# A change to a kernel

A Trainium2 kernel in raw Bass. Each change is traced through the code before it is run; then its result is given, and at the end why.

## The inputs

From the reference program:

~~~python
kernel_name = 'mk_flamingo_gated_d1_seqx_r8_a2ba96'
~~~

The reference program's inputs, by name, type and shape:

~~~text
x: float32 [4, 256, 256]
ctx_1024: float32 [4, 256, 128]
fside_BxSx2_0: float32 [4, 256, 2]
g_xattn: float32 [1]
g_ffn: float32 [1]
L0_xattn_Wq: float32 [256, 256]
L0_xattn_Wkv: float32 [128, 512]
L0_xattn_Wout: float32 [256, 256]
L0_xattn_bout: float32 [256]
L0_ffn_sw1: float32 [2, 256, 176]
L0_ffn_sb1: float32 [2, 176]
L0_ffn_sw2: float32 [2, 176, 256]
L0_ffn_sb2: float32 [2, 256]
L0_ffn_rw1: float32 [32, 256, 176]
L0_ffn_rb1: float32 [32, 176]
L0_ffn_rw2: float32 [32, 176, 256]
L0_ffn_rb2: float32 [32, 256]
L0_ffn_router_w: float32 [256, 32]
L0_ffn_router_b: float32 [32]
~~~

## The kernel

This version passes the check below. Parts that the changes do not touch are left out, as marked.

~~~python
from contextlib import ExitStack
import numpy as np
import concourse.bass as bass
from concourse import mybir
ALU = mybir.AluOpType
ACT = mybir.ActivationFunctionType
AX = mybir.AxisListType
F32 = mybir.dt.float32
F32R = mybir.dt.float32r
BF16 = mybir.dt.bfloat16
P = 128
WARM_UP, WARM_START, WARM_FILL = 7, 11, 6
BANK = 512
def gated_cross_attention_moe(
    nc, x, ctx, pos, g_xattn, g_ffn, wq, wkv, wout, bout,
    sw1, sb1, sw2, sb2, rw1, rb1, rw2, rb2, router_w, router_b, out,
):
    B, N, D = x.shape
    C = ctx.shape[2]
    HD = 8
    H = D // HD
    NT = B * N // P
    TB = N // P
    KD = D // P
    GH = 4
    HR = P // GH
    NG = H // GH
    GROUPS = B * NG
    PAIRS = GROUPS // 2
    SLOT = HR // 2
    TOK = B * N
    HALF = TOK // 2
    SCALE = float(1.0 / np.sqrt(np.float32(HD)))
    EPS = 1e-5
    NS, _, HID = sw1.shape
    NE = rw1.shape[0]
    TOPK = 6
    UNUSED, TAKEN = float(np.float32(-3.0e38)), float(np.float32(3.0e38))
    RT = NE * HID // P
    assert RT * P == NE * HID and HALF == BANK and C == P and NS * HID % P + NE == P
    SFULL, SREST = divmod(NS * HID, P)
    SHT = SFULL + 1
    TILES = SHT + RT
    RING, AHEAD = 5, 2
    SB_ROW = RT
    R_MAX = 3 * HD
    with ExitStack() as keep:
        def sb(name, shape, dt=F32, where=keep):
            return where.enter_context(nc.sbuf_tensor(name, shape, dt))
        def sem(name):
            return keep.enter_context(nc.semaphore(name))
# ... lines 52 to 78 left out
        def sa(name, shape, dt=F32):
            return sb(name, shape, dt, early)
# ... lines 81 to 96 left out
        QK = [sa(f"QK{i}", [P, 2, N], F32R) for i in range(RING)]
        QT = [sa(f"QT{i}", [P, N], F32R) for i in range(2)]
# ... lines 99 to 113 left out
        G = [sb(f"G{i}", [P, TOK]) for i in range(3)]
# ... lines 115 to 130 left out
        gd = nc.dram_tensor("gates_by_expert", [NE, TOK], F32, kind="Internal").ap()
        yT = xT32
        res = attn
        psum = keep.enter_context(nc.psum_tensor("psum", [P, 8, BANK], F32))
# ... lines 135 to 150 left out
        q_mm, kv_mm, rot_ok, qkv_read, hi_ok, lo_ok, v_ok = (
            sem(n) for n in ("q_mm", "kv_mm", "rot_ok", "qkv_read", "hi_ok", "lo_ok", "v_ok"))
        t_mm, t_ok, s_mm, s_max, mhi_ok, m_ok, t2_mm, q2_ok, st_mm, exp_ok, pv_mm, o_ok, ot_mm, rd_ok, norm_ok = (
            sem(n) for n in ("t_mm", "t_ok", "s_mm", "s_max", "mhi_ok", "m_ok", "t2_mm", "q2_ok",
                             "st_mm", "exp_ok", "pv_mm", "o_ok", "ot_mm", "rd_ok", "norm_ok"))
        aT_mm, aT_ok, pj_mm, xn2_ok, x2T_mm, x2T_ok, rt_mm, lg_ok, pj_ok, xb_ok = (
# ... lines 157 to 170 left out
        A_KV = [psum[:, 2:4, :], psum[:, 4:6, :]]
        S_BANK, ST_BANK, O_BANK, T_BANK, T2_BANK = banks[0:3], banks[3:5], banks[5], banks[6], banks[7]
        C_AT = [T_BANK] * (B - 1) + [T2_BANK]
        C_PJ = [[T_BANK, T_BANK] for b in range(B - 1)] + [[T2_BANK, T_BANK]]
        C_XT, C_RTT, C_RT = [banks[2], banks[3], banks[4], T_BANK], banks[1], banks[2]
        Y_BANK = banks[0:4]
        H_BANK, GT_BANK = banks[4:8], banks[6:8]
        E_BANK = banks[4:8]
        ATTN_STEPS = [NG * (b + 1) + 5 for b in range(B - 1)]
        PROJ_STEPS = {NG * (b + 1) + 7 + 2 * t: (b, t) for b in range(B - 1) for t in range(TB)}
        SB, STB = len(S_BANK), len(ST_BANK)
        OUT_BANK = T2_BANK[:, N:2 * N]
        LAST_ST = {GROUPS - 2: [ST_BANK[0], ST_BANK[1], S_BANK[0], S_BANK[1]],
                   GROUPS - 1: [S_BANK[2], ST_BANK[0], ST_BANK[1], S_BANK[0]]}
        def st_bank(g, n):
            return LAST_ST[g][n] if g in LAST_ST else ST_BANK[n % STB]
        xf = x.rearrange("b (t p) d -> p (b t) d", p=P)
        of = out.rearrange("b (t p) d -> p (b t) d", p=P)
        def rows_to_partitions(v, n):
            return v.partition_broadcast(n)
# ... lines 191 to 194 left out
            def load_rows(b):
                sp.dma_start(x_sb[:, TB * b:TB * b + TB, :], xf[:, TB * b:TB * b + TB, :]).then_inc(x_ld[b], 16)
            def load_context(b):
                sp.dma_start(ctx_sb[:, TB * b:TB * b + TB, :], cf[:, TB * b:TB * b + TB, :]).then_inc(ctx_ld[b], 16)
# ... lines 199 to 233 left out
            def load_first(c, k):
                e0, e1 = c * NE // 2, (c + 1) * NE // 2
                sp.dma_start(w1d[:, k, e0:e1, :], w1v[:, k, e0:e1, :]).then_inc(w_ld[c], 16)
            def load_second(c, k):
                t0, t1 = (c * KD + k) * RT // (2 * KD), (c * KD + k + 1) * RT // (2 * KD)
                sp.dma_start(w2[:, t0:t1, :], w2v[:, t0:t1, :]).then_inc(w_ld[c], 16)
            def load_weights(c):
                for k in range(KD):
                    load_first(c, k)
                for k in range(KD):
                    load_second(c, k)
# ... lines 245 to 271 left out
        def _(pool):
            steps = [0]
            def then(ins):
                steps[0] += 1
                ins.then_inc(pool_step, 1)
                pool.wait_ge(pool_step, steps[0])
# ... lines 278 to 286 left out
            def inverse_root(n, tiles):
                pool.wait_ge(var_ok, n)
                pool.tensor_tensor(rough[:, tiles], veps[:, tiles], halves[:, tiles], ALU.pow).then_inc(root_ok, 1)
# ... lines 290 to 305 left out
            def residual_with_bias(n):
                if n == 0:
                    pool.wait_ge(act_step, 2)
                    pool.wait_ge(out_w_ld, 64)
                    then(pool.tensor_scalar(bout_sb[:, :], bout_sb[:, :], gx[:, 0:1], None, ALU.mult))
                    pool.wait_ge(xn_ok, NT)
                pool.tensor_tensor(x_sb[:, n, :], x_sb[:, n, :], bout_sb[:, :], ALU.add).then_inc(xb_ok, 1)
            def maxima(g):
                b, n = g // NG, g % NG
                dst = Qx[:, TB * b:TB * b + TB, GH * n:GH * n + GH, :]
                pool.wait_ge(s_max, 4 * g + 4)
                pool.tensor_copy(dst[:, :, :, R_MAX], nmax[g % 2][:, :, :]).then_inc(mhi_ok, 1)
                pool.wait_ge(mhi_ok, g + 1)
                pool.tensor_tensor(dst[:, :, :, R_MAX + 1], nmax[g % 2][:, :, :], dst[:, :, :, R_MAX],
                                   ALU.subtract).then_inc(m_ok, 1)
            def shared_high(t):
                if t == 0:
                    pool.wait_ge(ws_ld, 16 * (KD + 3))
                rows = P if t < SFULL else SREST
                pool.tensor_copy(w1h[t][:, :, 0:rows], w1s[:, :, P * t:P * t + rows]).then_inc(ws_hi, 1)
                pool.tensor_copy(w2h[t][:, :], w2s[:, t, :]).then_inc(ws_hi, 1)
            def shared_low_first(t):
                rows = P if t < SFULL else SREST
                pool.wait_ge(ws_hi, 2 * t + 1)
                pool.tensor_tensor(w1l[t][:, :, 0:rows], w1s[:, :, P * t:P * t + rows], w1h[t][:, :, 0:rows],
                                   ALU.subtract).then_inc(ws_ok, 1)
            def shared_low_second(t):
                pool.wait_ge(ws_hi, 2 * t + 2)
                pool.tensor_tensor(w2l[t][:, :], w2s[:, t, :], w2h[t][:, :], ALU.subtract).then_inc(ws_ok, 1)
            for g in range(GROUPS):
# ... lines 336 to 338 left out
                t, part = (g - NT) // 3, (g - NT) % 3
                if 0 <= t < SHT and part == 0:
                    shared_high(t)
                if 0 <= t < SHT and part == 1:
                    shared_low_first(t)
                if 0 <= t < SHT and part == 2:
                    shared_low_second(t)
            def shared_low_part(u):
                t, half = u // 2, u % 2
                rows = P if t < SFULL else SREST
                cols = slice(half * HALF, (half + 1) * HALF)
                pool.wait_ge(hh_ok, u + 1)
                pool.tensor_tensor(hl[t % 2][0:rows, cols], hr[half][0:rows, :], hh[t % 2][0:rows, cols],
                                   ALU.subtract).then_inc(hl_ok, 1)
# ... lines 353 to 385 left out
        def _(act):
            act.dma_start(pos_sb[:, :, :], pos.rearrange("b (t p) a -> p (b t) a", p=P)).then_inc(pos_ld, 16)
            def context(b):
                act.wait_ge(cT_mm, b + 1)
                act.activation(ctxT[:, TB * b:TB * b + TB, :],
                               A_CT[b % 2][:, (b // 2) * TB * P:(b // 2 + 1) * TB * P].rearrange("p (t q) -> p t q", q=P),
                               ACT.Copy).then_inc(cT_ok, 1)
            def normalise_rows(b, dst, done):
                for t in range(TB):
                    n = TB * b + t
                    act.activation(dst[:, t, :], x_sb[:, n, :], ACT.Identity, bias=shift[:, n:n + 1],
                                   scale=rstd[:, n:n + 1]).then_inc(done, 1)
            def evacuate(b):
                act.wait_ge(xT_mm, b + 1)
                act.activation(xnT[:, b], A_XT[b % 2].rearrange("p (t k q) -> p t k q", t=TB, k=KD), ACT.Copy).then_inc(xT_ok, 1)
# ... lines 401 to 404 left out
            def read_values(b):
                act.wait_ge(kv_mm, TB * (b + 1))
                for second in range(2):
                    act.activation(Vpairs[:, TB * b:TB * b + TB, :, second, :, SLOT * second:SLOT * second + HD],
                                   A_KV[b % 2][:, :, D:2 * D].rearrange("p t (m s h d) -> p t m s h d", s=2, h=GH, d=HD)[:, :, :, second],
                                   ACT.Copy).then_inc(v_ok, 1)
            def evacuate_t(i):
                act.wait_ge(t_mm, i + 1)
                act.activation(QK[i % RING][:, :, :], T_BANK[:, :].rearrange("p (a n) -> p a n", a=2), ACT.Copy).then_inc(t_ok, 1)
            def high_parts(b):
                rows = slice(TB * b, TB * b + TB)
                q32, k32 = (qk32[b % 2][:, n].rearrange("p t (h d) -> p t h d", d=HD) for n in range(2))
                act.wait_ge(rot_ok, 2 * b + 1)
                act.activation(Kx[:, rows, :, 0:HD], k32, ACT.Copy).then_inc(hi_ok, 1)
                act.activation(Kx[:, rows, :, HD:2 * HD], k32, ACT.Copy)
                act.wait_ge(rot_ok, 2 * b + 2)
                act.activation(Qx[:, rows, :, 0:HD], q32, ACT.Copy).then_inc(hi_ok, 1)
                act.activation(Qx[:, rows, :, 2 * HD:3 * HD], q32, ACT.Copy).then_inc(qkv_read, 1)
# ... lines 423 to 447 left out
            def exponentials(g, n):
                act.wait_ge(st_mm, 4 * g + n + 1)
                if n == 0 and g >= 2:
                    act.wait_ge(pv_mm, g - 1)
                act.activation(probs[g % 2][:, :, n, :],
                               st_bank(g, n)[:, :].rearrange("p (t q) -> p t q", t=TB),
                               ACT.Exp, scale=SCALE).then_inc(exp_ok, 1)
            def queries_with_max(g):
                act.wait_ge(t2_mm, g + 1)
                act.activation(QT[g % 2][:, :], T2_BANK[:, 0:N], ACT.Copy).then_inc(q2_ok, 1)
            def outputs_copied(p):
                act.wait_ge(pv_mm, 2 * p + 2)
                act.activation(oT[p % 2][:, :], O_BANK[:, 0:N], ACT.Copy).then_inc(o_ok, 1)
            def step(i):
# ... lines 462 to 464 left out
                if 0 <= late:
                    exponentials(late, 2)
                    exponentials(late, 3)
                if i >= 5 and i % 2:
                    outputs_copied((i - 5) // 2)
                if i + AHEAD < GROUPS:
# ... lines 471 to 476 left out
            def transposed_attention(b):
                act.wait_ge(aT_mm, b + 1)
                if b >= 2:
                    act.wait_ge(pj_mm, TB * (b - 1))
                act.activation(attnT[b % 2], C_AT[b].rearrange("p (t k q) -> p t k q", t=TB, k=KD), ACT.Copy).then_inc(aT_ok, 1)
# ... lines 482 to 497 left out
            def shared_relu(u):
                t, half = u // 2, u % 2
                rows = P if t < SFULL else SREST
                act.wait_ge(h_mm, u + 1)
                if t == 1:
                    act.wait_ge(hl_ok, u - 1)
                if t == 2:
                    act.wait_ge(hl2_ok, u - 3)
                act.activation(hr[half][0:rows, :], H_BANK[half][0:rows, :], ACT.Relu,
                               bias=b1half[0:rows, t:t + 1], scale=1.0 / NS).then_inc(relu_ok, 1)
            def shared_high_part(u):
                t, half = u // 2, u % 2
                if t >= 2:
                    act.wait_ge(y_mm, t - 1)
                act.wait_ge(relu_ok, u + 1)
                if t == SFULL:
                    act.wait_ge(gTf_ok[half], 1)
                act.activation(hh[t % 2][:, half * HALF:(half + 1) * HALF], hr[half][:, :],
                               ACT.Copy).then_inc(hh_ok, 1)
            def second_rows(b):
                act.wait_ge(x2T_mm, b + 1)
                cols = slice(TB * b * P, TB * (b + 1) * P)
                act.activation(xT32[:, :, cols].rearrange("p k (t q) -> p k t q", t=TB),
                               C_XT[b].rearrange("p (t k q) -> p k t q", t=TB, k=KD), ACT.Copy).then_inc(x2T_ok, 1)
            def second_rows_high(b):
                cols = slice(TB * b * P, TB * (b + 1) * P)
                act.wait_ge(x2T_ok, b + 1)
                act.activation(xTh[:, :, cols], xT32[:, :, cols], ACT.Copy).then_inc(xh_ok[b // (B // 2)], 1)
# ... lines 526 to 552 left out
                        cols = slice(half * HALF, (half + 1) * HALF)
                        act.wait_ge(hu_ok, it * 4 + (2 * j + half + 1))
                        act.wait_ge(y_mm, it * 2 + (SHT + j - 1))
                        act.nop().then_inc(act_sync, 1)
                        act.activation(hh[(SHT + j) % 2][:, cols], hu[2 * j + half][:, :], ACT.Relu).then_inc(rhh_ok, 1)
            for half in range(2):
                act.wait_ge(y_done, half + 1)
                act.activation(yT[:, 0, half * HALF:(half + 1) * HALF], Y_BANK[half][:, :], ACT.Identity,
                               bias=b1cols[:, TILES:TILES + 1], scale=1.0).then_inc(yT_ok[half], 1)
        @block.vector
        def _(dve):
            steps = [0]
            def then(ins):
                steps[0] += 1
                ins.then_inc(dve_step, 1)
                dve.wait_ge(dve_step, steps[0])
            TWO_PI = 2 * np.pi
            C1 = float(np.float32(6.28125))
            C2 = float(np.float32(TWO_PI - 6.28125))
            ROUND = float(1.5 * 2 ** 23)
            PI_BELOW = float(np.nextafter(np.float32(np.pi), np.float32(0)))
            FREQ1 = float(np.float32(10000.0) ** np.float32(-0.5))
            dve.memset(Kx[:, :, :, R_MAX:R_MAX + 2].bitcast(F32), 1.0)
            dve.memset(Kx[:, :, :, R_MAX + 2:HR].bitcast(F32), 0.0).then_inc(pads_ok, 1)
            dve.memset(consts[:, 0], 0.0).then_inc(consts_ok, 1)
            for n, value in enumerate((ROUND, -PI_BELOW)):
                dve.memset(consts[:, n + 1], value)
            dve.memset(consts[:, 3, 0:NT], 1.5)
            then(dve.memset(consts[:, 3, NT:2 * NT], EPS))
            dve.wait_ge(consts_ok, 1)
            dve.wait_ge(pos_ld, 16)
            sine = ang[:, 0].rearrange("p (t a f) -> p t a f", a=2, f=2)
            zeros = consts[:, 0].rearrange("p (t a f) -> p t a f", t=NT, a=2)
            both = [consts[:, n].rearrange("p (s t) -> p s t", s=2) for n in range(4)]
            for f, factor in enumerate((1.0, FREQ1)):
                ins = dve.scalar_tensor_tensor(out=sine[:, :, :, f], in0=pos_sb[:, :, :], scalar=factor,
                                               in1=zeros[:, :, :, f], op0=ALU.mult, op1=ALU.add)
            then(ins)
            then(dve.scalar_tensor_tensor(out=ang[:, 1], in0=ang[:, 0], scalar=float(np.pi / 2), in1=both[0][:, 0],
                                          op0=ALU.add, op1=ALU.add))
            then(dve.scalar_tensor_tensor(out=turns[:, :, :], in0=ang[:, :, :], scalar=float(1 / TWO_PI), in1=both[1],
                                          op0=ALU.mult, op1=ALU.add))
            then(dve.tensor_tensor(turns[:, :, :], turns[:, :, :], both[1], ALU.subtract))
            then(dve.scalar_tensor_tensor(out=ang[:, :, :], in0=turns[:, :, :], scalar=-C1, in1=ang[:, :, :],
                                          op0=ALU.mult, op1=ALU.add))
            then(dve.scalar_tensor_tensor(out=ang[:, :, :], in0=turns[:, :, :], scalar=-C2, in1=ang[:, :, :],
                                          op0=ALU.mult, op1=ALU.add))
            dve.scalar_tensor_tensor(out=ang[:, :, :], in0=ang[:, :, :], scalar=PI_BELOW, in1=both[2],
                                     op0=ALU.min, op1=ALU.max).then_inc(ang_ok, 1)
            def statistics(first, n):
                for t in range(first, first + n):
                    ins = dve.bn_stats(stats[:, t, :], x_sb[:, t, :])
                return ins
            roots = [0]
            def variances(first, n):
                rows = slice(first, first + n)
                for t in range(first, first + n):
                    ins = dve.bn_aggr(mv[:, t, :], stats[:, t, :])
                then(ins)
                dve.tensor_tensor(veps[:, rows], mv[:, rows, 1], consts[:, 3, NT:NT + n], ALU.add).then_inc(var_ok, 1)
            def inverse_deviations(first, n):
                rows = slice(first, first + n)
                roots[0] += 1
                dve.wait_ge(root_ok, roots[0])
                then(dve.tensor_tensor(newton[:, rows], rough[:, rows], rough[:, rows], ALU.mult))
                then(dve.tensor_tensor(newton[:, rows], newton[:, rows], veps[:, rows], ALU.mult))
                then(dve.scalar_tensor_tensor(out=newton[:, rows], in0=newton[:, rows], scalar=-0.5,
                                              in1=consts[:, 3, 0:n], op0=ALU.mult, op1=ALU.add))
                then(dve.tensor_tensor(rstd[:, rows], rough[:, rows], newton[:, rows], ALU.mult))
            def row_variances(first, n):
                for t in range(first, first + n, TB):
                    dve.wait_ge(x_ld[t // TB], 16)
                    ins = statistics(t, TB)
                then(ins)
                variances(first, n)
            def row_scales(first, n):
                rows = slice(first, first + n)
                inverse_deviations(first, n)
                dve.scalar_tensor_tensor(out=shift[:, rows], in0=mv[:, rows, 0], scalar=-1.0, in1=rstd[:, rows],
                                         op0=ALU.mult, op1=ALU.mult).then_inc(rstd_ok, 1)
            def normalise_rows(b, dst, done):
                for t in range(TB):
                    n = TB * b + t
                    dve.tensor_scalar(dst[:, t, :], x_sb[:, n, :], mv[:, n, 0:1], rstd[:, n:n + 1],
                                      ALU.subtract, ALU.mult).then_inc(done, 1)
            def multiply_turns(b, n, psum):
                rows = slice(TB * b, TB * b + TB)
                c8, s8 = (v[:, rows].rearrange("p t f c -> p t (f c)").unsqueeze(2).to_broadcast([P, TB, H, 8])
                          for v in (cos8, sin8))
                src = psum.rearrange("p t (h d) -> p t h d", d=HD)
                if b >= 2:
                    dve.wait_ge(rot_ok, 2 * (b - 1))
                for part, factor in enumerate((c8, s8)):
                    ins = dve.tensor_tensor(turned[b % 2][:, n, part].rearrange("p t (h d) -> p t h d", d=HD),
                                            src, factor, ALU.mult)
                ins.then_inc(turn_mul, 1)
            def add_turns(b, n):
                pairs = [v.rearrange("p t (m c) -> p (t m) c", c=2)
                         for v in (turned[b % 2][:, n, 0], turned[b % 2][:, n, 1], qk32[b % 2][:, n])]
                dve.wait_ge(turn_mul, 2 * b + 2 - n)
                if b >= 2:
                    dve.wait_ge(qkv_read, b - 1)
                    dve.wait_ge(lo_ok, 2 * (b - 1))
                dve.tensor_tensor(pairs[2][:, :, 0], pairs[0][:, :, 0], pairs[1][:, :, 1], ALU.add)
                dve.tensor_tensor(pairs[2][:, :, 1], pairs[0][:, :, 1], pairs[1][:, :, 0], ALU.add).then_inc(rot_ok, 1)
            row_variances(0, TB)
            row_variances(TB, TB)
            row_scales(0, TB)
            row_scales(TB, TB)
            dve.wait_ge(trig_ok, 1)
            f4 = consts[:, 0, 0:4 * NT].rearrange("p (t f) -> p t f", f=4)
            dve.tensor_tensor(cos8[:, :, :, :], trig[:, 1].unsqueeze(3).to_broadcast([P, NT, 4, 2]),
                              f4.unsqueeze(3).to_broadcast([P, NT, 4, 2]), ALU.add)
            dve.tensor_tensor(sin8[:, :, :, 0], trig[:, 0], f4, ALU.add)
            then(dve.tensor_tensor(sin8[:, :, :, 1], f4, trig[:, 0], ALU.subtract))
            for b in range(B):
                dve.wait_ge(v_ok, TB * (b + 1))
                multiply_turns(b, 1, A_KV[b % 2][:, :, 0:D])
                if b == 0:
                    row_variances(2 * TB, 2 * TB)
                    add_turns(b, 1)
                dve.wait_ge(q_mm, b + 1)
                multiply_turns(b, 0, A_Q[b % 2].rearrange("p (t n) -> p t n", t=TB))
                if b == 0:
                    row_scales(2 * TB, 2 * TB)
                if b:
                    add_turns(b, 1)
                add_turns(b, 0)
                if b == B - 1:
                    dve.wait_ge(b1_mm, 1)
                    dve.tensor_copy(b1cols[:, :], A_B1[:, 0:TILES + KD]).then_inc(b1_ok, 1)
                    dve.tensor_scalar(b1half[:, :], A_B1[:, SB_ROW:TILES], 1.0 / NS, None, ALU.mult).then_inc(b1_ok, 1)
            def row_max(i, n):
                if n == 0 and i >= 2:
                    dve.wait_ge(m_ok, i - 1)
                dve.wait_ge(s_mm, 4 * i + n + 1)
                dve.tensor_reduce(nmax[i % 2][:, :, n],
                                  S_BANK[(4 * i + n) % SB][:, :].rearrange("p (t k) -> p t k", t=TB),
                                  AX.X, ALU.max, negate=True).then_inc(s_max, 1)
            def normalise(p):
                b, g = p // (NG // 2), p % (NG // 2)
                o = OUT_BANK.rearrange("p (t h s c) -> p t s h c", t=TB, s=2, c=SLOT)
                if p >= 2:
                    dve.wait_ge(norm_ok, p - 1)
                dve.wait_ge(ot_mm, p + 1)
                dve.wait_ge(q2_ok, min(2 * p + 6, GROUPS))
                dve.reciprocal(rden[p % 2][:, :, :, :], o[:, :, :, :, HD]).then_inc(rd_ok, 1)
                dve.wait_ge(rd_ok, p + 1)
                for second in range(2):
                    first = GH * HD * (2 * g + second)
                    dst = attn[:, TB * b:TB * b + TB, first:first + GH * HD].rearrange("p t (h d) -> p t h d", d=HD)
                    ins = dve.tensor_tensor(dst, o[:, :, second, :, 0:HD],
                                            rden[p % 2][:, :, second].unsqueeze(3).to_broadcast([P, TB, GH, HD]), ALU.mult)
                ins.then_inc(norm_ok, 1)
            def residual(b, t):
                n = TB * b + t
                if n == 0:
                    dve.wait_ge(act_step, 2)
                    dve.wait_ge(xb_ok, NT)
                dve.wait_ge(pj_mm, n + 1)
                dve.scalar_tensor_tensor(out=x_sb[:, n, :], in0=C_PJ[b][t][:, t * D:(t + 1) * D],
                                         scalar=gx[:, 0:1], in1=x_sb[:, n, :],
                                         op0=ALU.mult, op1=ALU.add).then_inc(pj_ok, 1)
            for i in range(GROUPS + 4):
                if i >= 7 and i % 2:
                    normalise((i - 7) // 2)
                if i - 1 in PROJ_STEPS:
                    residual(*PROJ_STEPS[i - 1])
                if i < GROUPS:
                    row_max(i, 0)
                    row_max(i, 1)
                    row_max(i, 2)
                    row_max(i, 3)
                if i - 1 in PROJ_STEPS:
                    b, t = PROJ_STEPS[i - 1]
                    dve.wait_ge(pj_ok, TB * b + t + 1)
                    then(statistics(TB * b + t, 1))
                if i == GROUPS + 2:
                    variances(0, NT - TB)
            normalise(PAIRS - 1)
            inverse_deviations(0, NT - TB)
            for b in range(B - 1):
                normalise_rows(b, xn2[:, b], xn2_ok)
            for t in range(TB):
                residual(B - 1, t)
            dve.wait_ge(pj_ok, NT)
            then(statistics(NT - TB, TB))
            variances(NT - TB, TB)
            inverse_deviations(NT - TB, TB)
            normalise_rows(B - 1, xn2[:, B - 1], xn2_ok)
            cols = slice(TB * P, 2 * TB * P)
            dve.wait_ge(xh_ok[0], 2)
            dve.tensor_tensor(xTl[:, :, cols], xT32[:, :, cols], xTh[:, :, cols], ALU.subtract).then_inc(xl_ok[0], 1)
            dve.memset(lg[:, :, NE:], UNUSED)
            dve.wait_ge(rt_mm, 1)
            for t in range(TB):
                dve.tensor_tensor(lg[:, :, 0:NE].rearrange("p (b t) e -> p b t e", t=TB)[:, :, t],
                                  C_RT[:, t * P:(t + 1) * P].rearrange("p (b e) -> p b e", b=B),
                                  rtb_sb[:, :].unsqueeze(1).to_broadcast([P, B, NE]), ALU.add).then_inc(lg_ok, 1)
            def per_expert(v):
                return v.unsqueeze(2).to_broadcast([P, NT, NE])
            dve.wait_ge(lg_ok, TB)
            for t in range(NT):
                ins = dve.max(top8[:, t, :], lg[:, t, 0:NE])
            then(ins)
            dve.tensor_tensor(ex[:, :, :], lg[:, :, 0:NE], per_expert(top8[:, :, 0]), ALU.subtract).then_inc(sub_ok, 1)
            then(dve.memset(top8[:, :, TOPK:8], UNUSED))
            for t in range(NT):
                ins = dve.match_replace(rest[:, t, :], top8[:, t, :], lg[:, t, :], TAKEN)
            then(ins)
            dve.wait_ge(pexp_ok, 1)
            then(dve.scalar_tensor_tensor(out=sel[:, :, :], in0=rest[:, :, 0:NE], scalar=TAKEN, in1=ex[:, :, :],
                                          op0=ALU.is_equal, op1=ALU.mult))
            then(dve.tensor_reduce(red[:, 0], sel[:, :, :], AX.X, ALU.add))
            then(dve.reciprocal(red[:, 1], red[:, 0]))
            dve.tensor_tensor(gates[:, :, SREST:P], sel[:, :, :], per_expert(red[:, 1]), ALU.mult).then_inc(gates_ok, 1)
            def shared_low_part(u):
                t, half = u // 2, u % 2
                cols = slice(half * HALF, (half + 1) * HALF)
                dve.wait_ge(hh_ok, u + 1)
                dve.tensor_tensor(hl[t % 2][:, cols], hr[half][:, :], hh[t % 2][:, cols],
                                  ALU.subtract).then_inc(hl2_ok, 1)
            shared_low_part(2)
            shared_low_part(3)
            dve.wait_ge(gT_mm, 2)
            dve.wait_ge(hl2_ok, 2)
            dve.tensor_copy(hr[1][SREST:P, :], GT_BANK[1][SREST:P, :]).then_inc(gTf_ok[1], 1)
            shared_low_part(4)
            shared_low_part(5)
            with dve.Fori(0, RT // len(G)) as it:
                for j in range(len(G)):
                    k = (SHT + j) % 2
                    for half in range(2):
                        cols = slice(half * HALF, (half + 1) * HALF)
                        if half == 0:
                            dve.wait_ge(g_ld[j], it * 32 + 32)
                        dve.wait_ge(h_mm, it * (2 * len(G)) + (2 * (SHT + j) + half + 1))
                        dve.scalar_tensor_tensor(out=hu[2 * (j % 2) + half][:, :], in0=H_BANK[2 * (j % 2) + half],
                                                 scalar=b1cols[:, bass.ds(it * len(G) + j, 1)], in1=G[j][:, cols],
                                                 op0=ALU.add, op1=ALU.mult).then_inc(hu_ok, 1)
                    for half in range(2):
                        cols = slice(half * HALF, (half + 1) * HALF)
                        dve.wait_ge(rhh_ok, it * (2 * len(G)) + (2 * j + half + 1))
                        dve.scalar_tensor_tensor(out=hl[k][:, cols], in0=hu[2 * (j % 2) + half][:, :], scalar=0.0, in1=hh[k][:, cols],
                                                 op0=ALU.max, op1=ALU.subtract).then_inc(rhl_ok, 1)
            def second_half_rows(half):
                dve.wait_ge(y_done, half + 1)
                dve.tensor_scalar(yT[:, 1, half * HALF:(half + 1) * HALF], Y_BANK[2 + half][:, :],
                                  b1cols[:, TILES + 1:TILES + 2], None, ALU.add).then_inc(yT_ok[half], 1)
            second_half_rows(0)
            second_half_rows(1)
            for b in range(B):
                rows = slice(TB * b, TB * b + TB)
                dve.wait_ge(yb_mm, b + 1)
                dve.scalar_tensor_tensor(out=res[:, rows, :], in0=E_BANK[b].rearrange("p (t n) -> p t n", t=TB),
                                         scalar=gf[:, 0:1], in1=x_sb[:, rows, :],
                                         op0=ALU.mult, op1=ALU.add).then_inc(res_ok, 1)
        @block.tensor
        def _(pe):
            pe.wait_ge(ident_ok, 1)
            warmed = [0]
            def keep_warm(n, bank):
                for _ in range(n):
                    ins = pe.matmul(bank[:, 0:P], ident[:, :], ident[:, :], start=True, stop=True)
                ins.then_inc(warm, 1)
                warmed[0] += 1
                pe.wait_ge(warm, warmed[0])
            keep_warm(WARM_UP, A_B1)
            def context_transposed(b):
                pe.wait_ge(ctx_ld[b], 16)
                for t in range(TB):
                    n = ((b // 2) * TB + t) * P
                    ins = pe.transpose(A_CT[b % 2][:, n:n + P], ctx_sb[:, TB * b + t, :], ident[:, :])
                ins.then_inc(cT_mm, 1)
            def transposed_rows(b):
                pe.wait_ge(xn_ok, TB * (b + 1))
                if b >= 2:
                    pe.wait_ge(xT_ok, b - 1)
                for t in range(TB):
                    for k in range(KD):
                        n = (t * KD + k) * P
                        ins = pe.transpose(A_XT[b % 2][:, n:n + P], xn[:, b, t, k * P:(k + 1) * P], ident[:, :])
                ins.then_inc(xT_mm, 1)
            def keys_values(b):
                pe.wait_ge(wkv_ld, 16)
                pe.wait_ge(cT_ok, b + 1)
                if b >= 2:
                    pe.wait_ge(turn_mul, 2 * (b - 2) + 1)
                    pe.wait_ge(v_ok, TB * (b - 1))
                for t in range(TB):
                    pe.matmul(A_KV[b % 2][:, t, :], ctxT[:, TB * b + t, :], wkv_sb[:, :], start=True, stop=True).then_inc(kv_mm, 1)
            def queries(b):
                pe.wait_ge(xT_ok, b + 1)
                pe.wait_ge(cT_ok, B)
                pe.wait_ge(wq_ld, 16)
                if b >= 2:
                    pe.wait_ge(turn_mul, 2 * (b - 1))
                for t in range(TB):
                    for k in range(KD):
                        ins = pe.matmul(A_Q[b % 2][:, t * D:(t + 1) * D], xnT[:, b, t, k, :], wq_sb[:, k, :],
                                        start=(k == 0), stop=(k == KD - 1))
                ins.then_inc(q_mm, 1)
            context_transposed(0)
            context_transposed(1)
            keys_values(0)
            keys_values(1)
            transposed_rows(0)
            pe.wait_ge(cT_ok, 2)
            context_transposed(2)
            context_transposed(3)
            queries(0)
            transposed_rows(1)
            queries(1)
            keys_values(2)
            transposed_rows(2)
            queries(2)
            keys_values(3)
            transposed_rows(3)
            def transposes(i):
                b, g = i // NG, i % NG
                if i == 0:
                    pe.wait_ge(ident_ok, 2)
                if g == 0:
                    pe.wait_ge(qkv_read, b + 1)
                    pe.wait_ge(lo_ok, 2 * (b + 1))
                if i:
                    pe.wait_ge(t_ok, i)
                if i - AHEAD - 1 in ATTN_STEPS:
                    pe.wait_ge(aT_ok, ATTN_STEPS.index(i - AHEAD - 1) + 1)
                if i - AHEAD - 1 in PROJ_STEPS:
                    b_done, t_done = PROJ_STEPS[i - AHEAD - 1]
                    pe.wait_ge(pj_ok, TB * b_done + t_done + 1)
                for a, src in enumerate((Qx, Kx)):
                    for t in range(TB):
                        n = (a * TB + t) * P
                        ins = pe.transpose(T_BANK[:, n:n + P].bitcast(F32R),
                                           src[:, TB * b + t, GH * g:GH * g + GH, :].rearrange("p h r -> p (h r)"),
                                           ident_r[:, :])
                ins.then_inc(t_mm, 1)
            def pairs(*calls):
                for half in range(TB):
                    for call in calls:
                        call(half)
            def score(i, n):
                h = slice(HR * n, HR * n + HR)
                def call(qt):
                    if qt == 0 and n == 0:
                        pe.wait_ge(t_ok, i + 1)
                    if qt == 0 and 4 * i + n >= SB:
                        pe.wait_ge(s_max, 4 * i + n - SB + 1)
                    ins = pe.matmul(S_BANK[(4 * i + n) % SB][:, qt * N:(qt + 1) * N], QK[i % RING][h, 0, qt * P:(qt + 1) * P],
                                    QK[i % RING][h, 1, :], start=True, stop=True)
                    if qt == TB - 1:
                        ins.then_inc(s_mm, 1)
                return call
            def shifted_score(i, n):
                h = slice(HR * n, HR * n + HR)
                def call(kt):
                    if kt == 0 and n == 0:
                        pe.wait_ge(q2_ok, i + 1)
                    if kt == 0 and i < GROUPS - 2 and 4 * i + n >= STB:
                        pe.wait_ge(exp_ok, 4 * i + n - STB + 1)
                    if kt == 0 and i == GROUPS - 2 and n < STB:
                        pe.wait_ge(exp_ok, 4 * i + n - STB + 1)
                    if kt == 0 and i == GROUPS - 1 and n:
                        pe.wait_ge(exp_ok, 4 * i + n - GH)
                    ins = pe.matmul(st_bank(i, n)[:, kt * N:(kt + 1) * N],
                                    QK[i % RING][h, 1, kt * P:(kt + 1) * P], QT[i % 2][h, :], start=True, stop=True)
                    if kt == TB - 1:
                        ins.then_inc(st_mm, 1)
                return call
            def transposed_with_max(i):
                b, g = i // NG, i % NG
                pe.wait_ge(m_ok, i + 1)
                if i:
                    pe.wait_ge(q2_ok, i)
                if i >= 6 and i % 2 == 0:
                    pe.wait_ge(norm_ok, (i - 4) // 2)
                for t in range(TB):
                    ins = pe.transpose(T2_BANK[:, t * P:(t + 1) * P].bitcast(F32R),
                                       Qx[:, TB * b + t, GH * g:GH * g + GH, :].rearrange("p h r -> p (h r)"),
                                       ident_r[:, :])
                ins.then_inc(t2_mm, 1)
            def values(i):
                b, g = i // NG, i % NG
                second = i % 2
                pe.wait_ge(exp_ok, 4 * i + 4)
                if i and not second:
                    pe.wait_ge(o_ok, i // 2)
                for kt in range(TB):
                    for h in range(GH):
                        ins = pe.matmul(O_BANK[HR * h:HR * h + HR, 0:N], Vx[:, TB * b + kt, GH * g + h, :], probs[i % 2][:, kt, h, :],
                                        start=(kt == 0 and not second), stop=(kt == TB - 1 and bool(second)),
                                        skip_group_check=True)
                ins.then_inc(pv_mm, 1)
            def outputs(p):
                pe.wait_ge(o_ok, p + 1)
                pe.wait_ge(q2_ok, min(2 * p + 5, GROUPS))
                if p:
                    pe.wait_ge(norm_ok, p)
                for t in range(TB):
                    ins = pe.transpose(OUT_BANK[:, t * P:(t + 1) * P], oT[p % 2][:, t * P:(t + 1) * P], ident[:, :])
                ins.then_inc(ot_mm, 1)
            pe.wait_ge(pads_ok, 2)
            pe.wait_ge(xT_ok, 3)
            transposes(0)
            queries(3)
            pe.wait_ge(bias_ld, 48)
            pe.wait_ge(xT_ok, 4)
            pe.wait_ge(b2_ld, 16)
            pe.wait_ge(half_ok, 1)
            for k in range(KD):
                pe.matmul(A_B1[:, TILES + k:TILES + k + 1], sb2_sb[:, k * P:(k + 1) * P], mean[:, :], start=True, stop=True)
            pe.transpose(A_B1[:, 0:TILES], b1rows[:, :], ident[0:TILES, 0:TILES]).then_inc(b1_mm, 1)
            transposes(1)
            pe.wait_ge(turn_mul, 2 * (B - 1))
            pe.wait_ge(v_ok, TB * (B - 1))
            keep_warm(WARM_START, A_KV[0][:, 0])
            pe.wait_ge(v_pads_ok, 1)
            pe.wait_ge(turn_mul, 2 * B)
            pe.wait_ge(v_ok, NT)
            pe.wait_ge(b1_ok, 2)
            def attention_transposed(b):
                pe.wait_ge(norm_ok, NG // 2 * (b + 1))
                if b < B - 1:
                    pe.wait_ge(t_ok, min(ATTN_STEPS[b] + AHEAD + 1, GROUPS))
                if b:
                    pe.wait_ge(pj_ok, TB * b)
                for t in range(TB):
                    for k in range(KD):
                        n = (t * KD + k) * P
                        ins = pe.transpose(C_AT[b][:, n:n + P], attn[:, TB * b + t, k * P:(k + 1) * P], ident[:, :])
                ins.then_inc(aT_mm, 1)
            def output_projection(b, t):
                if t == 0:
                    pe.wait_ge(out_w_ld, 64)
                    pe.wait_ge(aT_ok, b + 1)
                if b < B - 1:
                    pe.wait_ge(t_ok, min(NG * (b + 1) + 7 + 2 * t + AHEAD + 1, GROUPS))
                    if t:
                        pe.wait_ge(pj_ok, TB * b + t)
                for k in range(KD):
                    ins = pe.matmul(C_PJ[b][t][:, t * D:(t + 1) * D], attnT[b % 2][:, t, k, :], wout_sb[:, k, :],
                                    start=(k == 0), stop=(k == KD - 1))
                ins.then_inc(pj_mm, 1)
            for i in range(GROUPS):
                shifted, weighted = i >= 2, i >= 3
                if weighted:
                    pairs(score(i, 0), shifted_score(i - 3, 2))
                    pairs(score(i, 1), shifted_score(i - 3, 3))
                    pairs(score(i, 2))
                else:
                    pairs(score(i, 0), score(i, 1), score(i, 2))
                if i + AHEAD < GROUPS:
                    transposes(i + AHEAD)
                if i >= 6 and i % 2 == 0:
                    outputs((i - 6) // 2)
                if i >= 1:
                    transposed_with_max(i - 1)
                if shifted:
                    pairs(score(i, 3), shifted_score(i - 2, 0))
                    pairs(shifted_score(i - 2, 1))
                else:
                    pairs(score(i, 3))
                if weighted:
                    values(i - 3)
                else:
                    keep_warm(WARM_FILL, O_BANK)
                if i in ATTN_STEPS:
                    attention_transposed(ATTN_STEPS.index(i))
                if i in PROJ_STEPS:
                    output_projection(*PROJ_STEPS[i])
            pairs(shifted_score(GROUPS - 3, 2), shifted_score(GROUPS - 3, 3))
            outputs(PAIRS - 3)
            transposed_with_max(GROUPS - 1)
            pe.wait_ge(s_max, 4 * GROUPS)
            pairs(*(shifted_score(GROUPS - 2, n) for n in range(GH)))
            values(GROUPS - 3)
            pairs(*(shifted_score(GROUPS - 1, n) for n in range(GH)))
            values(GROUPS - 2)
            output_projection(B - 2, TB - 1)
            outputs(PAIRS - 2)
            values(GROUPS - 1)
            outputs(PAIRS - 1)
            keep_warm(3, S_BANK[1])
            attention_transposed(B - 1)
            keep_warm(2, S_BANK[1])
            for t in range(TB):
                output_projection(B - 1, t)
            def second_rows_transposed(b):
                pe.wait_ge(xn2_ok, TB * (b + 1))
                for t in range(TB):
                    for k in range(KD):
                        n = (t * KD + k) * P
                        ins = pe.transpose(C_XT[b][:, n:n + P], xn2[:, b, t, k * P:(k + 1) * P], ident[:, :])
                ins.then_inc(x2T_mm, 1)
            def router_scores(b):
                pe.wait_ge(x2T_ok, b + 1)
                for k in range(KD):
                    ins = pe.matmul(C_RTT[NE * b:NE * b + NE, 0:N], rtw_sb[:, k, :],
                                    xT32[:, k, N * b:N * b + N], start=(k == 0), stop=(k == KD - 1))
                ins.then_inc(lgT_mm, 1)
            def hidden(t, k2, rows, halves=(0, 1), pair=0, r=None):
                for half in halves:
                    u = t * 2 + half
                    if r is None:
                        if t:
                            pe.wait_ge(relu_ok, u - 1)
                    elif isinstance(r, int) and r == 0:
                        pe.wait_ge(relu_ok, 2 * SHT - 1 + half)
                    elif isinstance(r, int) and r == 1:
                        pe.wait_ge(gTf_ok[half], 1)
                    else:
                        pe.wait_ge(hu_ok, r * 2 + half - 3)
                    pe.wait_ge(ws_ok, t * 2 + 1)
                    cols = slice(half * HALF, (half + 1) * HALF)
                    parts = [(w, v, k) for w, v in ((w1h, xTh), (w1l, xTh), (w1h, xTl)) for k in range(KD)]
                    for n, (w, v, k) in enumerate(parts):
                        if isinstance(t, int) and t == 0 and n in (0, 2 * KD):
                            pe.wait_ge((xl_ok if n else xh_ok)[half], B // 2)
                        ins = pe.matmul(H_BANK[2 * pair + half][0:rows, :], w[k2][:, k, 0:rows], v[:, k, cols],
                                        start=(n == 0), stop=(n == len(parts) - 1))
                    ins.then_inc(h_mm, 1)
            def result(t, k2, rows, halves=(0, 1), first=False, last=False):
                pe.wait_ge(ws_ok, t * 2 + 2)
                for half in halves:
                    if isinstance(t, int) and t == 0:
                        pe.wait_ge(hl_ok, half + 1)
                    elif isinstance(t, int) and t < SHT:
                        pe.wait_ge(hl2_ok, t * 2 + half - 1)
                    else:
                        pe.wait_ge(rhl_ok, t * 2 + (half + 1 - 2 * SHT))
                    cols = slice(half * HALF, (half + 1) * HALF)
                    for k in range(KD):
                        wc = slice(k * P, (k + 1) * P)
                        for n, (w, v) in enumerate(((w2h, hh), (w2l, hh), (w2h, hl))):
                            ins = pe.matmul(Y_BANK[2 * k + half], w[k2][0:rows, wc], v[t % 2 if isinstance(t, int) else k2][0:rows, cols],
                                            start=(first and n == 0), stop=(last and n == 2), skip_group_check=True)
                return ins
            for b in range(B - 1):
                second_rows_transposed(b)
            for b in range(B - 1):
                router_scores(b)
            keep_warm(5, O_BANK)
            second_rows_transposed(B - 1)
            hidden(0, 0, P, halves=(0,))
            router_scores(B - 1)
            pe.wait_ge(lgT_ok, 1)
            for t in range(TB):
                ins = pe.transpose(C_RT[:, t * P:(t + 1) * P], lgT[:, t * P:(t + 1) * P], ident[:, :])
            ins.then_inc(rt_mm, 1)
            hidden(0, 0, P, halves=(1,))
            pe.wait_ge(lg_ok, TB)
            def gates_transposed(half):
                for c in range(NT // 2):
                    ins = pe.transpose(GT_BANK[half][:, c * P:(c + 1) * P], gates[:, half * (NT // 2) + c, :], ident[:, :])
                ins.then_inc(gT_mm, 1)
            hidden(1, 1, P)
            result(0, 0, P, first=True).then_inc(y_mm, 1)
            hidden(2, 2, SREST)
            pe.wait_ge(gates_ok, 1)
            pe.wait_ge(blank_ok, 1)
            gates_transposed(0)
            gates_transposed(1)
            result(1, 1, P).then_inc(y_mm, 1)
            hidden(SHT, SHT % 2, P, pair=0, r=0)
            result(SHT - 1, SHT - 1, P).then_inc(y_mm, 1)
            hidden(SHT + 1, (SHT + 1) % 2, P, pair=1, r=1)
            result(SHT, SHT % 2, P).then_inc(y_mm, 1)
            with pe.Fori(0, RT // 2 - 1) as it:
                for j in range(2):
                    t = it * 2 + (SHT + 1 + j)
                    hidden(t + 1, (SHT + j) % 2, P, pair=j, r=it * 2 + (j + 2))
                    result(t, (SHT + 1 + j) % 2, P).then_inc(y_mm, 1)
            for half in range(2):
                result(TILES - 1, (TILES - 1) % 2, P, halves=(half,), last=True).then_inc(y_done, 1)
            for b in range(B):
                pe.wait_ge(yT_ok[b // (B // 2)], 2)
                for t in range(TB):
                    for k in range(KD):
                        n = (TB * b + t) * P
                        ins = pe.transpose(E_BANK[b][:, (t * KD + k) * P:(t * KD + k + 1) * P],
                                           yT[:, k, n:n + P], ident[:, :])
                ins.then_inc(yb_mm, 1)
_INS = ['x', 'ctx_1024', 'fside_BxSx2_0', 'g_xattn', 'g_ffn', 'L0_xattn_Wq', 'L0_xattn_Wkv', 'L0_xattn_Wout',
        'L0_xattn_bout', 'L0_ffn_sw1', 'L0_ffn_sb1', 'L0_ffn_sw2', 'L0_ffn_sb2', 'L0_ffn_rw1', 'L0_ffn_rb1',
        'L0_ffn_rw2', 'L0_ffn_rb2', 'L0_ffn_router_w', 'L0_ffn_router_b']
_OUTS = [((4, 256, 256), 'float32')]
def kernel(**inputs):
    import numpy as _np
    import concourse.bacc as _bacc
    from concourse import mybir as _mybir
    from concourse.bass_utils import run_bass_kernel_spmd as _run
    nc = _bacc.Bacc("TRN2", target_bir_lowering=False, num_devices=1)
    arrays, args = {}, []
    for name in _INS:
        a = _np.ascontiguousarray(inputs[name])
        arrays[f"in_{name}_dram"] = a
        args.append(nc.dram_tensor(f"in_{name}_dram", a.shape, _mybir.dt.from_np(a.dtype), kind="ExternalInput").ap())
    for i, (shape, dtype) in enumerate(_OUTS):
        dt = _mybir.dt.from_np(_np.dtype(dtype))
        args.append(nc.dram_tensor(f"out_{i}_dram", shape, dt, kind="ExternalOutput").ap())
    gated_cross_attention_moe(nc, *args)
    r = _run(nc, [arrays], core_ids=[0])
    got = tuple(r.results[0][f"out_{i}_dram"] for i in range(len(_OUTS)))
    return got[0]
~~~

## The check

Each version is built for the chip and then run in the instruction-level simulator with its race detector on. The run must end, and the outputs must be finite and agree with the reference within bounds. A version can fail by a data race, a semaphore race, a deadlock, NaN or inf, wrong values, a read of memory that it has not written, or a refusal by the build. The simulator fills memory that was never written with NaN and refuses most reads of bytes that still belong to an earlier tile. The race detector takes semaphore waits and drains, with what follows from them, as order. Queue order serves between TensorE's matmuls and transposes, except in the row-tile case below; on another engine it does not order a compute instruction's write after an earlier compute instruction's read, whatever the distance. It also counts as data races, when nothing orders them, two engines on one PSUM bank and 32-partition quadrant, reads included; two matmuls from different row tiles of one tiling mode into one bank and quadrant; and two Pool instructions in which different Q7 cores both read or both write the same 16 partitions, the cores being counted from each operand's start partition. A wait on an engine's compute instruction covers its earlier compute instructions. Most reads of SBUF or PSUM bytes last written under another tensor's name are refused, padding included.

## Change 1, to the kernel above

~~~diff
--- before.py
+++ after.py
@@ -695,7 +695,7 @@
                 if p >= 2:
                     dve.wait_ge(norm_ok, p - 1)
                 dve.wait_ge(ot_mm, p + 1)
-                dve.wait_ge(q2_ok, min(2 * p + 6, GROUPS))
+                dve.wait_ge(t2_mm, min(2 * p + 6, GROUPS))
                 dve.reciprocal(rden[p % 2][:, :, :, :], o[:, :, :, :, HD]).then_inc(rd_ok, 1)
                 dve.wait_ge(rd_ok, p + 1)
                 for second in range(2):
~~~

### Trace

1. The diff has one hunk, in `normalise(p)` on the Vector engine. The wait `dve.wait_ge(q2_ok, min(2 * p + 6, GROUPS))` becomes `dve.wait_ge(t2_mm, min(2 * p + 6, GROUPS))`. The semaphores are `q2_ok` (ScalarE, after copying `T2_BANK[:, 0:N]` into `QT`) and `t2_mm` (TensorE, after the transposes into `T2_BANK`). The bank touched is `T2_BANK` = bank 7, which also holds `OUT_BANK = T2_BANK[:, N:2 * N]`.

2. Sizes. x is (4, 256, 256), so B=4, N=256, D=256, H=32, GH=4, NG=8, GROUPS=32, PAIRS=16, TB=2. `OUT_BANK` is columns 256:512 of bank 7 and the queries with max use columns 0:256. Both halves lie in one bank and cover all four quadrants.

3. Accessors of bank 7 in the attention loop. TensorE writes it in `transposed_with_max(i)` (-> `t2_mm` = i+1) and in `outputs(p)` (-> `ot_mm` = p+1). ScalarE reads it in `queries_with_max(g)`, which waits `t2_mm >= g+1` and raises `q2_ok` to g+1. VectorE reads it in `normalise(p)`. The check counts reads by two engines on one bank and quadrant as a race.

4. First trip, p=0. `outputs(0)` is issued at i=6, after waiting `q2_ok >= 5`. The following `transposed_with_max(5)` waits `m_ok >= 6` and `q2_ok >= 5`; the norm wait `if i >= 6 and i % 2 == 0` does not apply to 5. It raises `t2_mm` to 6. ScalarE then reads columns 0:256 in `queries_with_max(5)`, raising `q2_ok` to 6. The old wait of 6 in `normalise(0)` placed VectorE after that read.

5. With the new wait, `normalise(0)` needs `ot_mm >= 1` and `t2_mm >= 6`. `queries_with_max(5)` is released by the same `t2_mm >= 6`. Does another wait order the VectorE reciprocal after the ScalarE copy 5? `normalise(0)` runs at VectorE i=7, before `row_max(7, 0)`. Earlier VectorE waits include `s_mm` up to 4*6+3+1 = 28, from `score(6, 3)`.

6. TensorE issues `score(6, 3)` after `transposed_with_max(5)`, in `pairs(score(i, 3), shifted_score(i - 2, 0))`. In that pairing the first call is `score(6,3)` with qt=0, then `shifted_score(4, 0)` with kt=0, which waits `q2_ok >= 5`, then `score(6,3)` with qt=1, which increments `s_mm`. So `s_mm >= 28` carries `q2_ok >= 5` only. `shifted_score(5, 0)` with `q2_ok >= 6` comes at i=7, after `score(7, 0..2)`. No wait for 6 is implied.

7. Could the other direction order them, ScalarE copy 5 after `normalise(0)`? `queries_with_max` waits only for `t2_mm`. Its place in ScalarE's `step(i)` is partly left out, so neighbouring waits are unseen. Something requiring `norm_ok >= 1`, or a later VectorE increment, before copy 5 would be needed, directly or through another engine. `transposed_with_max(6)` is the first TensorE item with `norm_ok >= 1`, and it follows copy 5. Waits of ScalarE on `s_mm` or `t_mm` would carry nothing about `norm_ok` at that point.

8. Could ScalarE be behind VectorE through work issued later than copy 5? `normalise(0)` precedes `row_max(7, 0)`, so `s_max >= 29` would imply the normalise finished. Copy 5 is needed by `shifted_score(5, 0)` at TensorE i=7. Before it, `score(7, 0..2)` wait `s_max` up to 4*7+2-3+1 = 28. `transposed_with_max(6)` waits `m_ok >= 7`, hence `s_max >= 28`, and also `q2_ok >= 6`. It therefore cannot be what holds copy 5 back. The printed chain leaves both readers free after `t2_mm >= 6`.

9. Middle trip, p=5: `t2_mm >= 16` releases both `queries_with_max(15)` and `normalise(5)`, the same pattern. Last trip, p=15: the count is min(36, 32) = 32, and `outputs(15)` itself waited `q2_ok >= 32`, so `ot_mm >= 16` carries the order there. The same holds for p=14, but not for p=13, where `outputs(13)` waits `q2_ok >= 31` while `normalise(13)` formerly waited 32, leaving a gap.

10. Does the loss deadlock or alter values in the simulator? The new wait is weaker, since `q2_ok = n` implies `t2_mm >= n`, so no cycle arises. The two readers use disjoint columns, so the data stay finite and right unless a collision is modelled. The Trainium skill's PSUM page states that ScalarE and VectorE reads in one bank and quadrant collide even at disjoint columns.

11. Weighing. The remaining waits leave `reciprocal` on `OUT_BANK` and the ScalarE copy from `T2_BANK[:, 0:N]` unordered for p=0 to 13. The semaphore itself is monotone with a single incrementing engine, so no semaphore race is expected. The forecast is a PSUM bank conflict reported as a data race, first at `normalise(0)` against `queries_with_max(5)`. The residual doubt is the unseen order within ScalarE's `step`.

Verdict before the run: it fails with a data race (chance of passing: 4 in 100).

### Result

The version failed with a data race.

~~~text
PsumBankConflict: PSUM bank conflict (core 0): Activation READ(psum) and the earlier DVE READ(psum) both use PSUM bank 7, partitions 0-31, and nothing orders them: the earlier instruction is DVE instruction #115 and engine Activation is only synchronized with DVE instructions through #111.
Prior Instruction I-1455 : DVE Reciprocal wait:S[t2_mm]>=6 out=[dt.float32@rden0_set:[[16, 128], [1, 16]]] in=[dt.float32@psum_set+3848:[[4096, 128], [128, 2], [16, 2], [32, 4]]]  update:S[rd_ok]++1
Current Instruction I-753 : ACT Activation wait:S[t2_mm]>=6 out=[dt.float32r@QT1_set:[[256, 128], [1, 256]]] in=[dt.float32@psum_set+3584:[[4096, 128], [1, 256]], 0, 1, 0] func=ActivationFunctionType.Copy  update:S[q2_ok]++1
~~~

## Trying a fix

Step 5 of the trace found it: DVE I-1455 is the reciprocal of normalise(0), ACT I-753 is queries_with_max(5), and both wait only S[t2_mm]>=6 on bank 7. Keeping the new wait, the odd copy must follow its normalise through norm_ok, for p=0 to 13.

~~~diff
--- before.py
+++ after.py
@@ -455,4 +455,6 @@
             def queries_with_max(g):
                 act.wait_ge(t2_mm, g + 1)
+                if g >= 5 and g % 2:
+                    act.wait_ge(norm_ok, (g - 3) // 2)
                 act.activation(QT[g % 2][:, :], T2_BANK[:, 0:N], ACT.Copy).then_inc(q2_ok, 1)
             def outputs_copied(p):
~~~

Copy 2p+5 now follows normalise(p); older copies precede it through outputs(p), later ones follow through transposed_with_max(2p+6). The new risk is a deadlock: normalise(p) follows row_max(2p+6, 3), whose paired shifted_score needs exponentials(2p+3, 2). Those likely precede the copy in ScalarE's step, though its call lies in left-out lines. The last odd copy, 31, needs norm_ok 14, while outputs(13) needs only q2_ok 31. The order looks free of cycles. Chance of passing: 88 in 100.

The patched version passed the check.

The pass confirms that the added `norm_ok` wait orders the odd copies after their `normalise` and that no deadlock or wrong value follows; it was not run on a chip. The forecast's place for the late exponentials was a guess at left-out lines of `step`. The patch cures the fault and keeps the `t2_mm` wait. The other place is the wait in `normalise(p)`, which would take the change back.

## Why change 1 failed

The check and the Trainium skill's PSUM page both judge by bank and quadrant, reads included. A producer's semaphore shows that the data are written; that a reader has finished is shown by the reader's own semaphore, by that of a later compute instruction or drain on its engine, or by a wait that follows from one of these. Before the change, the `q2_ok` wait gave that order.

A chip can be harmed too: that page reports that such overlapping reads raise `PSUM_COLLISION` and mostly return wrong data. Whether they overlap here on a chip was not run.

The trace in hindsight. The forecast was right, by the real cause. Steps 5, 6 and 8 decide the case, and they hold. Step 7 rested partly on the left-out part of `step(i)`; the message settles that doubt, since Activation is synchronized with DVE only through #111 and the reciprocal is #115. The pairs that step 9 expects at p=5 and p=13 were not shown failing, since the message names only the first. The patched version orders them as well, and it passed.

To carry over. When a wait moves from a consumer's semaphore to its producer's, list every engine that the producer releases and check whether two of them then touch one PSUM bank and quadrant, even as reads of disjoint columns.
